# A change to a kernel

A Trainium2 kernel in Tile for eight cores. Each change is traced through the code before it is run; then its result is given, and at the end why.

## The inputs

From the reference program:

~~~python
kernel_name = 'mk_decoder_preln_d1_seqx_r8_98e28b'
~~~

The reference program's inputs, by name, type and shape, before any split over the cores:

~~~text
x: bfloat16 [64, 128, 128]
ctx_1024: bfloat16 [64, 77, 128]
L0_attn_Wqkv: bfloat16 [128, 384]
L0_attn_Wo: bfloat16 [128, 128]
L0_attn_bo: bfloat16 [128]
L0_xattn_Wq: bfloat16 [128, 128]
L0_xattn_bq: bfloat16 [128]
L0_xattn_Wk: bfloat16 [128, 128]
L0_xattn_bk: bfloat16 [128]
L0_xattn_Wv: bfloat16 [128, 128]
L0_xattn_bv: bfloat16 [128]
L0_xattn_Wo: bfloat16 [128, 128]
L0_xattn_bo: bfloat16 [128]
L0_xattn_w1: bfloat16 [64, 3]
L0_xattn_b1: bfloat16 [64]
L0_xattn_w2: bfloat16 [64, 64]
L0_xattn_b2: bfloat16 [64]
L0_xattn_w3: bfloat16 [1, 64]
L0_xattn_b3: bfloat16 [1]
L0_ffn_gate_w: bfloat16 [8, 128]
L0_ffn_w_gate: bfloat16 [512, 128]
L0_ffn_w_up: bfloat16 [512, 128]
L0_ffn_w_down: bfloat16 [128, 512]
L0_ffn_A1: bfloat16 [8, 16, 128]
L0_ffn_B1: bfloat16 [8, 512, 16]
L0_ffn_A3: bfloat16 [8, 16, 128]
L0_ffn_B3: bfloat16 [8, 512, 16]
L0_ffn_A2: bfloat16 [8, 16, 512]
L0_ffn_B2: bfloat16 [8, 128, 16]
~~~

## The kernel

This version passes the check below.

~~~python
import math
import ml_dtypes
import numpy as np
import concourse.bass as bass
import concourse.tile as tile
from concourse import mybir
from concourse.kernels.custom_comms.mesh import tile_mesh_allgather_device
BF = mybir.dt.bfloat16
F16 = mybir.dt.float16
FR = mybir.dt.float32r
I32 = mybir.dt.int32
F32 = mybir.dt.float32
U32 = mybir.dt.uint32
AF = mybir.ActivationFunctionType
OP = mybir.AluOpType
AX = mybir.AxisListType
SHARD = ("core_a", "core_b", "hbm")
NB, T, C, H, S2 = 8, 128, 128, 16, 77
G, GB = 2, 4
LO, HI = math.log(0.1), math.log(10.0)
NEG = -30000.0
SHIFT = 10.5
DMIN = 2.0 ** -10
EPS = 1e-5
RS8 = 1.0 / math.sqrt(8.0)
def input_shard_spec():
    return {"x": (SHARD, None, None), "ctx_1024": (SHARD, None, None)}
def _consts():
    p = np.arange(128)
    half = 4
    inv = 1.0 / 10000.0 ** (np.arange(half, dtype=np.float32) / half)
    t = np.arange(T, dtype=np.float32)
    fr = np.einsum("i,j->ij", t, inv).astype(np.float32)
    cos = np.repeat(np.cos(fr), 2, axis=-1)
    sin = np.repeat(np.sin(fr), 2, axis=-1)
    d = p % 8
    cosT = cos[:, d].T
    sinT = sin[:, d].T * np.where(d % 2 == 0, -1.0, 1.0)[:, None]
    maskj = (((p // 8) % 4)[:, None] == np.arange(4)[None]).astype(np.float32)
    headm = ((p // 8)[:, None] == np.arange(16)[None]).astype(np.float32)
    rowm = np.zeros((128, 16), np.float32)
    for g in range(4):
        for j in range(4):
            rowm[32 * g + j, 4 * g + j] = 1.0
    rowj = (p[:, None] % 32 == np.arange(4)[None]).astype(np.float32)
    f32 = np.concatenate([cosT, sinT, maskj, headm, rowm, rowj], axis=1).astype(np.float32)
    ident = np.eye(128)
    q, k = np.meshgrid(p, p, indexing="ij")
    mqk = np.where(q >= k, 0.0, NEG)
    sel = np.zeros((128, 4, 128))
    for j in range(4):
        sel[p % 32 == j, j, :] = -1.0
    rsum = np.zeros((128, 128))
    for r in range(128):
        rsum[:, r] = (p // 8) == 4 * (r // 32) + (r % 4)
    iota_er = np.repeat(np.arange(8), 16)[None].repeat(128, 0)
    bf = np.concatenate([ident, mqk, mqk.T, sel.reshape(128, 512), iota_er, rsum], axis=1)
    return f32, bf.astype(ml_dtypes.bfloat16)
def kernel(tc, ins, outs):
    nc = tc.nc
    ins = {k: v[tuple(slice(None) for _ in v.shape)] for k, v in ins.items()}
    out = outs[0][:, :, :]
    f32c, bfc = _consts()
    f32_d = nc.inline_tensor(f32c, name="cst_f32")
    bf_d = nc.inline_tensor(bfc, name="cst_bf16")
    mm = nc.tensor.matmul
    with (
        tc.sbuf_pool(name="const", bufs=1) as cp,
        tc.sbuf_pool(name="big", bufs=1) as bp,
        tc.sbuf_pool(name="work", bufs=2) as wp,
        tc.sbuf_pool(name="small", bufs=3) as sp,
        tc.sbuf_pool(name="ffn", bufs=4) as fp,
        tc.psum_pool(name="psS", bufs=4) as psS,
        tc.psum_pool(name="psQ", bufs=2) as psQ,
        tc.psum_pool(name="psM", bufs=2) as psM,
    ):
        def S_tile(dt=F32, shape=(128, 512)):
            return psS.tile(list(shape), dt, name="S")
        def Q_tile(shape=(128, 512), dt=F32):
            return psQ.tile(list(shape), dt, name="Q")
        def M_tile(shape, dt=F32):
            return psM.tile(list(shape), dt, name="M")
        sched = []
        def at(t, fn, *a):
            sched.append((t, len(sched), fn, a))
        def flush(upto=1e9):
            sched.sort(key=lambda e: e[:2])
            while sched and sched[0][0] < upto:
                _, _, fn, a = sched.pop(0)
                fn(*a)
        x_sb = bp.tile([128, NB, C], BF, name="x_sb")
        xr = ins["x"].rearrange("b t c -> t b c")
        nc.sync.dma_start(out=x_sb[:, 0:4], in_=xr[:, 0:4])
        cf = cp.tile([128, 296], F32, name="cf")
        nc.scalar.dma_start(out=cf[:], in_=f32_d[:, :])
        cb = cp.tile([128, 1152], BF, name="cb")
        nc.sync.dma_start(out=cb[:], in_=bf_d[:, :])
        nc.scalar.dma_start(out=x_sb[:, 4:8], in_=xr[:, 4:8])
        wqkv = cp.tile([128, 384], BF, name="wqkv")
        nc.sync.dma_start(out=wqkv[:], in_=ins["L0_attn_Wqkv"][:, :])
        wo = cp.tile([128, 128], BF, name="wo")
        nc.scalar.dma_start(out=wo[:], in_=ins["L0_attn_Wo"][:, :])
        cos, sin = cf[:, 0:128], cf[:, 128:256]
        maskj, headm, rowm = cf[:, 256:260], cf[:, 260:276], cf[:, 276:292]
        rowj = cf[:, 292:296]
        ident, mqk, mkq = cb[:, 0:128], cb[:, 128:256], cb[:, 256:384]
        sel = cb[:, 384:896].rearrange("p (j k) -> p j k", j=4)
        iota_er = cb[:, 896:1024]
        rsum = cb[:, 1024:1152]
        def bcast_load(eng, name, src, n):
            t = cp.tile([128, n], BF, name=name)
            eng.dma_start(out=t[:], in_=src.partition_broadcast(128))
            return t
        bo1 = bcast_load(nc.sync, "bo1", ins["L0_attn_bo"], 128)
        bo2 = bcast_load(nc.sync, "bo2", ins["L0_xattn_bo"], 128)
        bvb = bcast_load(nc.sync, "bvb", ins["L0_xattn_bv"], 128)
        w1b = bcast_load(nc.sync, "w1b", ins["L0_xattn_w1"].flatten(), 192)
        b3b = bcast_load(nc.sync, "b3b", ins["L0_xattn_b3"], 1)
        ctx_sb = bp.tile([S2, NB, C], BF, name="ctx_sb")
        nc.gpsimd.dma_start(out=ctx_sb[:], in_=ins["ctx_1024"].rearrange("b k c -> k b c"))
        xw = cp.tile([128, 4, 128], BF, name="xw")
        for i, n in enumerate(("Wq", "Wk", "Wv", "Wo")):
            nc.scalar.dma_start(out=xw[:, i], in_=ins["L0_xattn_" + n][:, :])
        cols = cp.tile([128, 2], BF, name="cols")
        nc.gpsimd.dma_start(out=cols[:, 0:1], in_=ins["L0_xattn_bq"].unsqueeze(1))
        nc.gpsimd.dma_start(out=cols[:, 1:2], in_=ins["L0_xattn_bk"].unsqueeze(1))
        w1n = cp.tile([64, 3], BF, name="w1n")
        nc.gpsimd.dma_start(out=w1n[:], in_=ins["L0_xattn_w1"][:, :])
        w2n = cp.tile([64, 64], BF, name="w2n")
        nc.gpsimd.dma_start(out=w2n[:], in_=ins["L0_xattn_w2"][:, :])
        bcols = cp.tile([64, 3], BF, name="bcols")
        nc.gpsimd.dma_start(out=bcols[:, 0:1], in_=ins["L0_xattn_b1"].unsqueeze(1))
        nc.gpsimd.dma_start(out=bcols[:, 1:2], in_=ins["L0_xattn_b2"].unsqueeze(1))
        nc.gpsimd.dma_start(out=bcols[:, 2:3], in_=ins["L0_xattn_w3"].rearrange("o i -> i o"))
        wgn = cp.tile([128, 4, 128], BF, name="wgn")
        nc.sync.dma_start(out=wgn[:], in_=ins["L0_ffn_w_gate"].rearrange("(p i) d -> p i d", i=4))
        wun = cp.tile([128, 4, 128], BF, name="wun")
        nc.scalar.dma_start(out=wun[:], in_=ins["L0_ffn_w_up"].rearrange("(p i) d -> p i d", i=4))
        wdn = cp.tile([128, 512], BF, name="wdn")
        nc.sync.dma_start(out=wdn[:], in_=ins["L0_ffn_w_down"][:, :])
        a2n = cp.tile([128, 512], BF, name="a2n")
        nc.scalar.dma_start(out=a2n[:], in_=ins["L0_ffn_A2"].rearrange("e r f -> (e r) f"))
        a13 = cp.tile([128, 2, 128], BF, name="a13")
        nc.sync.dma_start(out=a13[:, 0], in_=ins["L0_ffn_A1"].rearrange("e r d -> (e r) d"))
        nc.scalar.dma_start(out=a13[:, 1], in_=ins["L0_ffn_A3"].rearrange("e r d -> (e r) d"))
        b13 = cp.tile([128, 2, 8, 64], BF, name="b13")
        nc.sync.dma_start(out=b13[:, 0], in_=ins["L0_ffn_B1"].rearrange("e (p i) r -> p e (i r)", i=4))
        nc.scalar.dma_start(out=b13[:, 1], in_=ins["L0_ffn_B3"].rearrange("e (p i) r -> p e (i r)", i=4))
        b2n = cp.tile([128, 8, 16], BF, name="b2n")
        nc.sync.dma_start(out=b2n[:], in_=ins["L0_ffn_B2"].rearrange("e d r -> d e r"))
        gwn = cp.tile([8, 128], BF, name="gwn")
        nc.scalar.dma_start(out=gwn[:], in_=ins["L0_ffn_gate_w"][:, :])
        wr = cp.tile([128, 5, 128], FR, name="wr")
        nc.vector.tensor_copy(out=wr[:, 0:3], in_=wqkv[:].rearrange("p (a k) -> p a k", a=3))
        wv2 = wqkv[:, 0:256].rearrange("p (n two) -> p n two", two=2)
        wr2 = wr[:, 3:5].rearrange("p a (n two) -> p (a n) two", two=2)
        nc.vector.tensor_copy(out=wr2[:, :, 0:1], in_=wv2[:, :, 1:2])
        nc.vector.tensor_copy(out=wr2[:, :, 1:2], in_=wv2[:, :, 0:1])
        identf = cp.tile([128, 128], F32, name="identf")
        nc.scalar.copy(out=identf[:], in_=ident)
        pw = cp.tile([128, 4], F32, name="pw")
        nc.gpsimd.memset(pw[:], -0.5)
        pw2 = cp.tile([128, 2], F32, name="pw2")
        nc.gpsimd.memset(pw2[:, 0:1], 0.5)
        nc.gpsimd.memset(pw2[:, 1:2], -0.5)
        negh = cp.tile([128, 128], F16, name="negh")
        nc.gpsimd.memset(negh[:], -1.0)
        ones = cp.tile([128, 1], F16, name="ones")
        nc.gpsimd.memset(ones[:], 1.0)
        onesb = cp.tile([128, 1], BF, name="onesb")
        nc.gpsimd.memset(onesb[:], 1.0)
        identh = cp.tile([128, 128], F16, name="identh")
        wof = cp.tile([128, 128], FR, name="wof")
        selh = cp.tile([128, 4, 128], F16, name="selh")
        x1 = bp.tile([128, NB, C], F32, name="x1")
        xb = bp.tile([128, NB, C], F32, name="xb")
        x2 = bp.tile([128, NB, C], F32, name="x2")
        y = bp.tile([128, NB, C], BF, name="y")
        stats = [bp.tile([128, NB, 2], F32, name=f"mv{k}") for k in range(3)]
        rstds = [bp.tile([128, NB], F32, name=f"rstd{k}") for k in range(3)]
        grp = lambda t, g4: t[32 * g4:32 * g4 + 32]
        v3 = lambda a, n=4: a.rearrange("p (b q) -> p b q", b=n)
        bc4 = lambda a: a.unsqueeze(1).broadcast_to([128, 4, 128])
        def ln_stats(k, src, b):
            st = sp.tile([128, 6], F32, name="st")
            nc.vector.bn_stats(out=st[:], in_=src[:, b])
            nc.vector.bn_aggr(out=stats[k][:, b], in_=st[:])
        def ln_rstd(k, b0, n):
            ve = sp.tile([128, 4], F32, name="ve")
            nc.gpsimd.tensor_scalar(out=ve[:, 0:n], in0=stats[k][:, b0:b0 + n, 1], scalar1=EPS, scalar2=None, op0=OP.add)
            nc.gpsimd.tensor_tensor(out=rstds[k][:, b0:b0 + n], in0=ve[:, 0:n], in1=pw[:, 0:n], op=OP.pow)
        def ln_norm(k, src, b0, n, pt, eng):
            xn = wp.tile([128, 4, 128], F32, name="xn")
            for i in range(n):
                b = b0 + i
                eng.tensor_scalar(
                    out=xn[:, i], in0=src[:, b], scalar1=stats[k][:, b, 0:1], scalar2=rstds[k][:, b:b + 1],
                    op0=OP.subtract, op1=OP.mult)
                nc.tensor.transpose(pt[:, 128 * i:128 * i + 128], xn[:, i], identf[:])
        selfbuf = [
            (bp.tile([128, 4, 4, 128], FR, name=f"QMs{g}"), bp.tile([128, 512], FR, name=f"KTs{g}"),
             bp.tile([128, 4, 16, 18], F16, name=f"Vs{g}"), bp.tile([128, 4, 4, 128], F16, name=f"MQs{g}")) for g in range(G)]
        dmin = bp.tile([128, NB], F32, name="dmin")
        lsb = {}
        def self_ln(g):
            for i in range(4):
                ln_stats(0, x_sb, 4 * g + i)
            ln_rstd(0, 4 * g, 4)
        def self_norm(g):
            pt = M_tile([128, 512])
            ln_norm(0, x_sb, 4 * g, 4, pt, nc.vector)
            xnT = wp.tile([128, 512], FR, name="xnT")
            nc.scalar.copy(out=xnT[:], in_=pt[:])
            lsb["xnT", g] = xnT
        def self_qk(g, o):
            QM, KT, V, MQ = selfbuf[g]
            xnT = lsb["xnT", g]
            if o == 0:
                dst = wp.tile([128, 512], FR, name="QT")
                lsb["QT", g] = dst
            else:
                dst = KT
            pq = Q_tile()
            mm(pq[:], wr[:, o], xnT[:], start=True, stop=True)
            pr = Q_tile()
            mm(pr[:], wr[:, 3 + o], xnT[:], start=True, stop=True)
            t1 = wp.tile([128, 512], F32, name="t1")
            t2 = wp.tile([128, 512], F32, name="t2")
            sq = wp.tile([128, 512], BF, name="sq")
            nc.vector.tensor_tensor(out=v3(t1[:]), in0=v3(pq[:]), in1=bc4(cos), op=OP.mult)
            nc.scalar.activation(out=sq[:], in_=pq[:], func=AF.Square)
            nc.vector.tensor_tensor(out=v3(t2[:]), in0=v3(pr[:]), in1=bc4(sin), op=OP.mult)
            nc.gpsimd.tensor_tensor(out=dst[:], in0=t1[:], in1=t2[:], op=OP.add)
            pn = S_tile()
            mm(pn[:], rsum, sq[:], start=True, stop=True)
            lsb["pn", g, o] = pn
        def self_v(g):
            QM, KT, V, MQ = selfbuf[g]
            xnT = lsb["xnT", g]
            pv = M_tile([128, 4, 128])
            for i in range(4):
                mm(pv[:, i], xnT[:, 128 * i:128 * i + 128], wr[:, 2], start=True, stop=True)
            pvr = pv[:].rearrange("p b (h d) -> p b h d", h=16)
            nc.gpsimd.memset(V[:, :, :, 16:18], 1.0)
            nc.scalar.copy(out=V[:, :, :, 0:8], in_=pvr)
            nc.vector.tensor_tensor(out=V[:, :, :, 8:16], in0=pvr, in1=V[:, :, :, 0:8], op=OP.subtract)
        def self_bound(g):
            QM, KT, V, MQ = selfbuf[g]
            QT = lsb["QT", g]
            for j in range(4):
                nc.vector.tensor_scalar(out=QM[:, :, j], in0=v3(QT[:]), scalar1=maskj[:, j:j + 1], scalar2=None, op0=OP.mult)
            kq = sp.tile([128, 2], F32, name="kq")
            pn0, pn1 = lsb["pn", g, 0], lsb["pn", g, 1]
            nc.vector.tensor_reduce(out=kq[:, 0:1], in_=pn1[:], axis=AX.X, op=OP.max)
            nc.vector.tensor_reduce(out=kq[:, 1:2], in_=pn0[:], axis=AX.X, op=OP.add)
            nc.vector.tensor_scalar(out=kq[:, 1:2], in0=kq[:, 1:2], scalar1=1.0 / 512, scalar2=None, op0=OP.mult)
            rt = sp.tile([128, 2], F32, name="rt")
            nc.gpsimd.tensor_tensor(out=rt[:], in0=kq[:], in1=pw2[:], op=OP.pow)
            ab = sp.tile([128, 2], F32, name="ab")
            nc.vector.tensor_scalar(out=ab[:, 0:1], in0=rt[:, 0:1], scalar1=rt[:, 1:2], scalar2=0.505, op0=OP.mult, op1=OP.mult)
            nc.vector.tensor_scalar(out=ab[:, 1:2], in0=ab[:, 0:1], scalar1=kq[:, 1:2], scalar2=-SHIFT / RS8, op0=OP.mult, op1=OP.add)
            cT = wp.tile([128, 512], F16, name="cT")
            nc.vector.tensor_scalar(out=cT[:], in0=pn0[:], scalar1=ab[:, 0:1], scalar2=ab[:, 1:2], op0=OP.mult, op1=OP.add)
            for j in range(4):
                nc.vector.tensor_scalar(out=MQ[:, :, j], in0=v3(cT[:]), scalar1=rowj[:, j:j + 1], scalar2=None, op0=OP.mult)
        def self_max(b):
            g, i = divmod(b, 4)
            QM, KT, V, _ = selfbuf[g]
            K = KT[:, 128 * i:128 * i + 128]
            mp = wp.tile([128, 4, 32], F32, name="mps")
            nc.gpsimd.memset(mp[:], 0.0)
            for g4 in range(4):
                s = Q_tile()
                mm(s[:], ident, mqk.unsqueeze(1).broadcast_to([128, 4, 128]), start=True, stop=False, skip_group_check=True)
                for j in range(4):
                    mm(s[:, 128 * j:128 * j + 128], grp(QM, g4)[:, i, j], grp(K, g4), start=False, stop=(j == 3), skip_group_check=True)
                nc.vector.tensor_reduce(out=mp[:, g4, 0:4], in_=v3(s[:]), axis=AX.X, op=OP.max)
            pt = M_tile([128, 128])
            nc.tensor.transpose(pt[:], mp[:].rearrange("p a b -> p (a b)"), identf[:])
            mT = wp.tile([128, 128], F16, name="mT")
            nc.vector.tensor_copy(out=mT[:], in_=pt[:])
            lsb["mT", b] = mT
        def self_A(b, g4, safe=False):
            g, i = divmod(b, 4)
            QM, KT, V, MQ = selfbuf[g]
            K = KT[:, 128 * i:128 * i + 128]
            if g4 == 0:
                lsb["P", b] = wp.tile([128, 16, 128], F16, name="P")
            P = lsb["P", b]
            s = S_tile()
            if safe:
                mm(s[:], ident, mkq.unsqueeze(1).broadcast_to([128, 4, 128]), start=True, stop=False, skip_group_check=True)
            mm(s[:], grp(K, g4), grp(QM, g4)[:, i].rearrange("p j q -> p (j q)"), start=not safe, stop=False, skip_group_check=True)
            if safe:
                for j in range(4):
                    mm(s[:, 128 * j:128 * j + 128], grp(selh, g4)[:, j], grp(lsb["mT", b], g4), start=False, stop=(j == 3), skip_group_check=True)
            else:
                mm(s[:], grp(negh, g4), grp(MQ, g4)[:, i].rearrange("p j q -> p (j q)"), start=False, stop=True, skip_group_check=True)
            nc.scalar.activation(out=P[:, 4 * g4:4 * g4 + 4].rearrange("p j q -> p (j q)"), in_=s[:], func=AF.Exp, scale=RS8)
            if not safe and g4 % 2 == 1:
                Ph = P[:, 4 * g4 - 4:4 * g4 + 4]
                nc.gpsimd.affine_select(
                    out=Ph, in_=Ph, pattern=[[0, 8], [1, 128]], compare_op=OP.is_ge, fill=0.0, base=0, channel_multiplier=-1)
        def self_B(b, safe=False):
            g, i = divmod(b, 4)
            V = selfbuf[g][2]
            P = lsb["P", b]
            po = M_tile([128, 16, 18])
            for h in range(16):
                mm(po[:, h], P[:, h], V[:, i, h], start=True, stop=True)
            rec = sp.tile([128, 16], F32, name="rec")
            nc.vector.reciprocal(out=rec[:], in_=po[:, :, 16])
            ol = wp.tile([128, 16, 8], F32, name="ol")
            nc.scalar.copy(out=ol[:], in_=po[:, :, 8:16])
            nc.vector.tensor_tensor(out=ol[:], in0=po[:, :, 0:8], in1=ol[:], op=OP.add)
            if not safe:
                nc.vector.tensor_reduce(out=dmin[:, b:b + 1], in_=po[:, :, 16], axis=AX.X, op=OP.min)
            O = wp.tile([128, 16, 8], F32, name="O")
            nc.gpsimd.tensor_tensor(out=O[:], in0=ol[:], in1=rec[:].unsqueeze(2).broadcast_to([128, 16, 8]), op=OP.mult)
            lsb["O", b] = O
        def self_C(b):
            pt2 = M_tile([128, 128])
            nc.tensor.transpose(pt2[:], lsb["O", b][:].rearrange("p h d -> p (h d)"), identf[:])
            OT = wp.tile([128, 128], FR, name="OT")
            nc.scalar.copy(out=OT[:], in_=pt2[:])
            lsb["OT", b] = OT
        def self_D(b):
            py = M_tile([128, 128])
            mm(py[:], lsb["OT", b][:], wof[:], start=True, stop=True)
            nc.vector.tensor_tensor(out=x1[:, b], in0=py[:], in1=xb[:, b], op=OP.add)
            ln_stats(1, x1, b)
        xwT = cp.tile([128, 4, 128], BF, name="xwT")
        xwq = cp.tile([128, 128], FR, name="xwq")
        colsf = cp.tile([128, 2], F32, name="colsf")
        bq, bk = colsf[:, 0:1], colsf[:, 1:2]
        ctxT = bp.tile([128, NB, S2], BF, name="ctxT")
        KX = bp.tile([128, NB, S2], F16, name="KX")
        ksum = bp.tile([128, NB], F32, name="ksum")
        kbar = bp.tile([128, NB], F32, name="kbar")
        Vx = bp.tile([S2, NB, 16, 9], F16, name="Vx")
        def xprep_a():
            nc.gpsimd.tensor_copy(out=identh[:], in_=ident)
            nc.gpsimd.tensor_copy(out=wof[:], in_=wo[:])
            for g in range(G):
                nc.gpsimd.tensor_tensor(
                    out=xb[:, 4 * g:4 * g + 4], in0=x_sb[:, 4 * g:4 * g + 4],
                    in1=bo1[:].unsqueeze(1).broadcast_to([128, 4, 128]), op=OP.add)
        def xprep_b():
            ptw = Q_tile((128, 8, 128), BF)
            for i in range(4):
                nc.tensor.transpose(ptw[:, i], xw[:, i], ident)
            nc.scalar.copy(out=xwT[:], in_=ptw[:, 0:4])
            nc.gpsimd.tensor_copy(out=xwq[:], in_=xwT[:, 0])
            nc.gpsimd.tensor_copy(out=colsf[:], in_=cols[:])
            ptc = Q_tile((128, 8, 128), BF)
            for b in range(NB):
                nc.tensor.transpose(ptc[:, b, 0:S2], ctx_sb[:, b], ident[0:S2, 0:S2])
            nc.scalar.copy(out=ctxT[:], in_=ptc[:, :, 0:S2])
            nc.gpsimd.memset(Vx[:, :, :, 8:9], 1.0)
        def xprep_c(g):
            pk = Q_tile((128, 4, S2))
            mm(pk[:].rearrange("p b k -> p (b k)"), xwT[:, 1], ctxT[:, 4 * g:4 * g + 4].rearrange("p b k -> p (b k)"), start=True, stop=True)
            nc.scalar.copy(out=KX[:, 4 * g:4 * g + 4], in_=pk[:])
            nc.vector.tensor_reduce(out=ksum[:, 4 * g:4 * g + 4], in_=pk[:], axis=AX.X, op=OP.add)
            nc.vector.tensor_scalar(out=kbar[:, 4 * g:4 * g + 4], in0=ksum[:, 4 * g:4 * g + 4], scalar1=1.0 / S2, scalar2=bk, op0=OP.mult, op1=OP.add)
            pv = Q_tile((S2, 4, 128))
            for i in range(4):
                mm(pv[:, i], ctxT[:, 4 * g + i], xwT[:, 2], start=True, stop=True)
            nc.vector.tensor_tensor(
                out=Vx[:, 4 * g:4 * g + 4, :, 0:8], in0=pv[:].rearrange("p b (h d) -> p b h d", h=16),
                in1=bvb[0:S2].rearrange("p (h d) -> p h d", h=16).unsqueeze(1).broadcast_to([S2, 4, 16, 8]), op=OP.add)
        w1f = cp.tile([128, 4, 64], F32, name="w1f")
        bcf = cp.tile([64, 3], F32, name="bcf")
        b1f = cp.tile([64, 1], F32, name="b1f")
        w2T = cp.tile([64, 64], F32, name="w2T")
        w3r = cp.tile([64, 128], F32, name="w3r")
        b3f = cp.tile([128, 1], F32, name="b3f")
        lnhalf = cp.tile([128, 1], F32, name="lnhalf")
        def xprep_d():
            w1v = w1b[:].rearrange("p (o i) -> p o i", i=3)
            for idx, (i, sc) in enumerate(((0, RS8), (1, RS8 / 128.0), (2, 1.0 / (128.0 * 76.0)), (1, RS8))):
                nc.gpsimd.tensor_scalar(out=w1f[:, idx], in0=w1v[:, :, i], scalar1=sc, scalar2=None, op0=OP.mult)
            nc.gpsimd.tensor_copy(out=bcf[:], in_=bcols[:])
            w1nf = cp.tile([64, 1], F32, name="w1nf")
            nc.gpsimd.tensor_scalar(out=w1nf[:], in0=w1n[:, 2:3], scalar1=-1.0 / (77.0 * 76.0), scalar2=None, op0=OP.mult)
            nc.gpsimd.tensor_tensor(out=b1f[:], in0=w1nf[:], in1=bcf[:, 0:1], op=OP.add)
            ptw2 = Q_tile((64, 64), BF)
            nc.tensor.transpose(ptw2[:], w2n[:], ident[0:64, 0:64])
            nc.scalar.copy(out=w2T[:], in_=ptw2[:])
            nc.gpsimd.tensor_copy(out=w3r[:], in_=bcf[:, 2:3].broadcast_to([64, 128]))
            nc.gpsimd.tensor_copy(out=b3f[:], in_=b3b[:])
            nc.gpsimd.memset(lnhalf[:], math.log(0.5))
            nc.gpsimd.memset(mall[0][:], 0.0)
            nc.gpsimd.memset(mall[1][:], 0.0)
            nc.gpsimd.tensor_copy(out=selh[:], in_=sel)
        xbuf = [
            (bp.tile([128, 4, 4, 128], F16, name=f"QMx{g}"), bp.tile([128, 4, 4, 128], F16, name=f"MQ{g}"),
             bp.tile([128, 2, 4], F32, name=f"itk{g}")) for g in range(G)]
        mall = [bp.tile([128, 4, 4, 32], F32, name=f"mall{g}") for g in range(G)]
        qsum = bp.tile([128, NB], F32, name="qsum")
        sums = bp.tile([128, 2, G, 64], F32, name="sums")
        def x_ln(b0):
            ln_rstd(1, b0, 2)
        def x_q(b0):
            g, i0 = divmod(b0, 4)
            QM = xbuf[g][0]
            pt = M_tile([128, 256])
            ln_norm(1, x1, b0, 2, pt, nc.gpsimd)
            xnT = wp.tile([128, 256], FR, name="xnT2")
            nc.vector.tensor_copy(out=xnT[:], in_=pt[:])
            pq = M_tile([128, 256])
            mm(pq[:], xwq[:], xnT[:], start=True, stop=True)
            QT = wp.tile([128, 256], F16, name="QTx")
            nc.vector.tensor_scalar(out=QT[:], in0=pq[:], scalar1=bq, scalar2=None, op0=OP.add)
            nc.vector.tensor_reduce(out=qsum[:, b0:b0 + 2], in_=v3(pq[:], 2), axis=AX.X, op=OP.add)
            for j in range(4):
                nc.vector.tensor_scalar(out=QM[:, i0:i0 + 2, j], in0=v3(QT[:], 2), scalar1=maskj[:, j:j + 1], scalar2=None, op0=OP.mult)
        def x_A(b, g4):
            g, i = divmod(b, 4)
            QM = xbuf[g][0]
            s = Q_tile()
            for j in range(4):
                mm(s[:, S2 * j:S2 * j + S2], grp(QM, g4)[:, i, j], grp(KX, g4)[:, b], start=True, stop=True)
            nc.vector.tensor_reduce(out=mall[g][:, i, g4, 0:4], in_=s[:, 0:4 * S2].rearrange("p (j k) -> p j k", j=4), axis=AX.X, op=OP.max)
        def x_B(b):
            g, i = divmod(b, 4)
            MQ = xbuf[g][1]
            pt = M_tile([128, 128])
            nc.tensor.transpose(pt[:], mall[g][:, i].rearrange("p a b -> p (a b)"), identf[:])
            mT = wp.tile([128, 128], F16, name="mT")
            nc.vector.tensor_copy(out=mT[:], in_=pt[:])
            for j in range(4):
                nc.gpsimd.tensor_scalar(out=MQ[:, i, j], in0=mT[:], scalar1=rowj[:, j:j + 1], scalar2=None, op0=OP.mult)
        def x_scores(s, b, g4, Kl, Nl):
            g, i = divmod(b, 4)
            QM, MQ, _ = xbuf[g]
            mm(s, grp(Kl, g4), grp(QM, g4)[:, i].rearrange("p j q -> p (j q)"), start=True, stop=False, skip_group_check=True)
            mm(s, grp(Nl, g4), grp(MQ, g4)[:, i].rearrange("p j q -> p (j q)"), start=False, stop=True, skip_group_check=True)
        def x_C(b, g4):
            if g4 == 0:
                lsb["e", b] = wp.tile([S2, 16, 128], F16, name="e1")
            e = lsb["e", b]
            s = S_tile()
            x_scores(s[0:S2], b, g4, KX[:, b], negh[:, 0:S2])
            nc.scalar.activation(out=e[:, 4 * g4:4 * g4 + 4].rearrange("p j q -> p (j q)"), in_=s[0:S2], func=AF.Exp, scale=RS8)
        def x_C2(b):
            e = lsb["e", b]
            e2 = wp.tile([S2, 16, 128], F16, name="e2")
            nc.vector.tensor_tensor(out=e2[:], in0=e[:], in1=e[:], op=OP.mult)
            lsb["e2", b] = e2
        def x_D(b):
            g, i = divmod(b, 4)
            se = M_tile([128, 2, 16])
            for h in range(16):
                mm(se[:, 0, h:h + 1], lsb["e", b][:, h], ones[0:S2], start=True, stop=True)
            for h in range(16):
                mm(se[:, 1, h:h + 1], lsb["e2", b][:, h], ones[0:S2], start=True, stop=True)
            nc.vector.tensor_copy(out=sums[:, :, g, 16 * i:16 * i + 16], in_=se[:])
        def net_a(g):
            qs = qsum[:, 4 * g:4 * g + 4]
            qb = sp.tile([128, 4], F32, name="qb")
            nc.gpsimd.tensor_scalar(out=qb[:], in0=qs, scalar1=1.0 / 128, scalar2=bq, op0=OP.mult, op1=OP.add)
            qk = sp.tile([128, 2, 4], F32, name="qk")
            nc.gpsimd.tensor_tensor(out=qk[:, 0], in0=qb[:], in1=kbar[:, 4 * g:4 * g + 4], op=OP.mult)
            nc.gpsimd.tensor_scalar(out=qk[:, 1], in0=qb[:], scalar1=bk, scalar2=None, op0=OP.mult)
            qkm = wp.tile([128, 2, 4, 16], F32, name="qkm")
            for a in range(2):
                nc.gpsimd.tensor_tensor(
                    out=qkm[:, a], in0=qk[:, a].unsqueeze(2).broadcast_to([128, 4, 16]),
                    in1=headm.unsqueeze(1).broadcast_to([128, 4, 16]), op=OP.mult)
            rec = sp.tile([128, 64], F32, name="rec64")
            nc.vector.reciprocal(out=rec[:], in_=sums[:, 0, g])
            ent = sp.tile([128, 64], F32, name="ent")
            nc.vector.tensor_tensor(out=ent[:], in0=rec[:], in1=sums[:, 1, g], op=OP.mult)
            nc.vector.tensor_tensor(out=ent[:], in0=ent[:], in1=rec[:], op=OP.mult)
            ph = M_tile([64, 64])
            mm(ph[:], w1f[:, 1], mall[g][:, :, :, 0:4], start=True, stop=False)
            mm(ph[:], w1f[:, 0], qkm[:, 0].rearrange("p a b -> p (a b)"), start=False, stop=False)
            mm(ph[:], w1f[:, 3], qkm[:, 1].rearrange("p a b -> p (a b)"), start=False, stop=False)
            mm(ph[:], w1f[:, 2], ent[:], start=False, stop=True)
            g1 = sp.tile([64, 64], F32, name="g1")
            nc.scalar.activation(out=g1[:], in_=ph[:], func=AF.Gelu, bias=b1f[:])
            ph2 = M_tile([64, 64])
            mm(ph2[:], w2T[:], g1[:], start=True, stop=True)
            g2 = sp.tile([64, 64], F32, name="g2")
            nc.scalar.activation(out=g2[:], in_=ph2[:], func=AF.Gelu, bias=bcf[:, 1:2])
            pl = M_tile([128, 64])
            mm(pl[:], w3r[:], g2[:], start=True, stop=True)
            lt = sp.tile([128, 64], F32, name="lt")
            nc.vector.tensor_scalar(out=lt[:], in0=pl[:], scalar1=b3f[:], scalar2=LO, op0=OP.add, op1=OP.max)
            nc.vector.tensor_scalar(out=lt[:], in0=lt[:], scalar1=HI, scalar2=None, op0=OP.min)
            it = sp.tile([128, 4, 16], F32, name="it")
            nc.scalar.activation(out=it[:].rearrange("p a b -> p (a b)"), in_=lt[:], func=AF.Exp, scale=-1.0, bias=lnhalf[:])
            for a, msk in enumerate((headm, rowm)):
                itm = sp.tile([128, 4, 16], F32, name="itm")
                nc.vector.tensor_tensor(out=itm[:], in0=it[:], in1=msk.unsqueeze(1).broadcast_to([128, 4, 16]), op=OP.mult)
                nc.vector.tensor_reduce(out=xbuf[g][2][:, a], in_=itm[:], axis=AX.X, op=OP.add)
        xb2 = bp.tile([128, NB, C], F32, name="xb2")
        def x2_bias(g):
            nc.gpsimd.tensor_tensor(
                out=xb2[:, 4 * g:4 * g + 4], in0=x1[:, 4 * g:4 * g + 4],
                in1=bo2[:].unsqueeze(1).broadcast_to([128, 4, 128]), op=OP.add)
        def x2_K(b):
            g, i = divmod(b, 4)
            itk = xbuf[g][2]
            K2 = wp.tile([128, S2], F16, name="K2")
            nc.vector.tensor_scalar(out=K2[:], in0=KX[:, b], scalar1=itk[:, 0, i:i + 1], scalar2=None, op0=OP.mult)
            N2 = wp.tile([128, S2], F16, name="N2")
            nc.vector.tensor_scalar(out=N2[:], in0=negh[:, 0:S2], scalar1=itk[:, 1, i:i + 1], scalar2=None, op0=OP.mult)
            lsb["K2", b] = (K2, N2)
        def x2_A(b, g4):
            if g4 == 0:
                lsb["P2", b] = wp.tile([128, 16, 128], F16, name="P")[0:S2]
            P = lsb["P2", b]
            s = S_tile()
            x_scores(s[0:S2], b, g4, *lsb["K2", b])
            nc.scalar.activation(out=P[:, 4 * g4:4 * g4 + 4].rearrange("p j q -> p (j q)"), in_=s[0:S2], func=AF.Exp)
        def x2_B(b):
            P = lsb["P2", b]
            po = M_tile([128, 16, 9])
            for h in range(16):
                mm(po[:, h], P[:, h], Vx[:, b, h], start=True, stop=True)
            rec = sp.tile([128, 16], F32, name="rec")
            nc.vector.reciprocal(out=rec[:], in_=po[:, :, 8])
            O = wp.tile([128, 16, 8], F16, name="O2")
            nc.vector.tensor_tensor(out=O[:], in0=po[:, :, 0:8], in1=rec[:].unsqueeze(2).broadcast_to([128, 16, 8]), op=OP.mult)
            lsb["O", b] = O
        def x2_C(b):
            pt2 = M_tile([128, 128], F16)
            nc.tensor.transpose(pt2[:], lsb["O", b][:].rearrange("p h d -> p (h d)"), identh[:])
            OT = wp.tile([128, 128], F16, name="OT2")
            nc.scalar.copy(out=OT[:], in_=pt2[:])
            lsb["OT", b] = OT
        def x2_D(b):
            py = M_tile([128, 128])
            mm(py[:], lsb["OT", b][:], xwT[:, 3], start=True, stop=True)
            nc.vector.tensor_tensor(out=x2[:, b], in0=py[:], in1=xb2[:, b], op=OP.add)
            ln_stats(2, x2, b)
        wgu = cp.tile([128, 8, 128], BF, name="wgu")
        wda = cp.tile([128, 8, 128], BF, name="wda")
        b13T = cp.tile([128, 8, 128], BF, name="b13T")
        mscT = cp.tile([128, 3, 128], BF, name="mscT")
        gwT = cp.tile([128, 8], F32, name="gwT")
        b13c = cp.tile([128, 2, 4, 8, 16], BF, name="b13c")
        def trans8(dst, srcs):
            pt = Q_tile((128, 8, 128), BF)
            for k, s in enumerate(srcs):
                nc.tensor.transpose(pt[:, k], s, ident)
            nc.scalar.copy(out=dst[:], in_=pt[:, 0:len(srcs)])
        def fprep(k):
            sf = lambda t, i: t[:].rearrange("p (f i) -> p i f", i=4)[:, i]
            if k == 0:
                trans8(wgu, [wgn[:, i] for i in range(4)] + [wun[:, i] for i in range(4)])
            if k == 1:
                trans8(wda, [sf(wdn, i) for i in range(4)] + [sf(a2n, i) for i in range(4)])
            if k == 2:
                for a in range(2):
                    nc.gpsimd.tensor_copy(out=b13c[:, a], in_=b13[:, a].rearrange("p e (i r) -> p i e r", i=4))
            if k == 3:
                trans8(b13T, [b13c[:, a, i].rearrange("p e r -> p (e r)") for a in range(2) for i in range(4)])
            if k == 4:
                trans8(mscT, [a13[:, 0], a13[:, 1], b2n[:].rearrange("p e r -> p (e r)")])
                ptg = Q_tile((128, 8), BF)
                nc.tensor.transpose(ptg[:], gwn[:], ident[0:8, 0:8])
                nc.scalar.copy(out=gwT[:], in_=ptg[:])
        ffn = [dict(
            xT=bp.tile([128, 512], BF, name=f"xT{g}"), mk=bp.tile([128, 2, 512], BF, name=f"mk{g}"),
            u=[bp.tile([128, 2, 512], BF, name=f"u{g}{a}") for a in range(2)], rw=bp.tile([128, 2, 4], F32, name=f"rw{g}")) for g in range(G)]
        def f_ln(g):
            ln_rstd(2, 4 * g, 4)
        def f_pre(g):
            F = ffn[g]
            pt = M_tile([128, 512])
            ln_norm(2, x2, 4 * g, 4, pt, nc.vector)
            xT = F["xT"]
            nc.scalar.copy(out=xT[:], in_=pt[:])
            xTf = wp.tile([128, 512], F32, name="t1")
            nc.vector.tensor_copy(out=xTf[:], in_=pt[:])
            pl = M_tile([128, 4, 8])
            for t in range(4):
                mm(pl[:, t], xTf[:, 128 * t:128 * t + 128], gwT[:], start=True, stop=True)
            lg = sp.tile([128, 4, 8], F32, name="lg")
            nc.vector.tensor_copy(out=lg[:], in_=pl[:])
            mx = sp.tile([128, 4, 8], F32, name="mx")
            ix = sp.tile([128, 4, 8], U32, name="ix")
            for t in range(4):
                nc.vector.max(out=mx[:, t], in_=lg[:, t])
                nc.vector.max_index(out=ix[:, t], in_max=mx[:, t], in_values=lg[:, t])
            ixf = sp.tile([128, 4, 2], F32, name="ixf")
            nc.vector.tensor_copy(out=ixf[:], in_=ix[:, :, 0:2])
            dl = sp.tile([128, 4], F32, name="dl")
            nc.vector.tensor_tensor(out=dl[:], in0=mx[:, :, 1], in1=mx[:, :, 0], op=OP.subtract)
            th = sp.tile([128, 4], F32, name="th")
            nc.scalar.activation(out=th[:], in_=dl[:], func=AF.Tanh, scale=0.5)
            rw = F["rw"]
            nc.vector.tensor_scalar(out=rw[:, 0], in0=th[:], scalar1=-0.5, scalar2=0.5, op0=OP.mult, op1=OP.add)
            nc.vector.tensor_scalar(out=rw[:, 1], in0=th[:], scalar1=0.5, scalar2=0.5, op0=OP.mult, op1=OP.add)
            pm = M_tile([128, 2, 4, 128], BF)
            for s in range(2):
                for t in range(4):
                    oh = sp.tile([128, 128], BF, name="oh")
                    nc.vector.tensor_scalar(out=oh[:], in0=iota_er, scalar1=ixf[:, t, s:s + 1], scalar2=2.0, op0=OP.is_equal, op1=OP.mult)
                    nc.tensor.transpose(pm[:, s, t], oh[:], ident)
            mk = F["mk"]
            nc.scalar.copy(out=mk[:], in_=pm[:].rearrange("p s t k -> p s (t k)"))
            md = wp.tile([128, 512], BF, name="md")
            nc.vector.tensor_tensor(out=md[:], in0=mk[:, 1], in1=mk[:, 0], op=OP.subtract)
            for a in range(2):
                pu = M_tile([128, 512])
                mm(pu[:], mscT[:, a], xT[:], start=True, stop=True)
                u = F["u"][a]
                nc.vector.tensor_tensor(out=u[:, 0], in0=pu[:], in1=mk[:, 0], op=OP.mult)
                nc.vector.tensor_tensor(out=u[:, 1], in0=pu[:], in1=md[:], op=OP.mult)
        def f_h(q, c):
            g, hf = divmod(q, 2)
            F = ffn[g]
            r = slice(256 * hf, 256 * hf + 256)
            s = S_tile(shape=(128, 2, 256))
            lsb["h", q, c] = s
            for a in range(2):
                mm(s[:, a], wgu[:, 4 * a + c], F["xT"][:, r], start=(a == 0), stop=False, skip_group_check=True)
                mm(s[:, a], b13T[:, 4 * a + c], F["u"][a][:, 0, r], start=False, stop=True, skip_group_check=True)
        def f_hd(q, c):
            g, hf = divmod(q, 2)
            F = ffn[g]
            r = slice(256 * hf, 256 * hf + 256)
            s = lsb["h", q, c]
            for a in range(2):
                mm(s[:, a], b13T[:, 4 * a + c], F["u"][a][:, 1, r], start=False, stop=True, skip_group_check=True)
        def f_act(q, c, k):
            s = lsb["h", q, c]
            sl = fp.tile([128, 256], BF, name="sl")
            nc.scalar.activation(out=sl[:], in_=s[:, 0], func=AF.Silu)
            act = fp.tile([128, 256], BF, name="act")
            nc.vector.tensor_tensor(out=act[:], in0=sl[:], in1=s[:, 1], op=OP.mult)
            lsb["act", q, c, k] = act
        def f_down(q, c, k):
            if c == 0 and k == 0:
                lsb["z", q] = Q_tile((128, 2, 256))
                lsb["o", q] = M_tile([128, 2, 2, 128])
            z, o, act = lsb["z", q], lsb["o", q], lsb["act", q, c, k]
            first = c == 0 and k == 0
            mm(z[:, k], wda[:, 4 + c], act[:], start=first, stop=(c == 3), skip_group_check=True)
            for t in range(2):
                mm(o[:, k, t], act[:, 128 * t:128 * t + 128], wda[:, c], start=(first and t == 0), stop=False, skip_group_check=True)
        def f_out(q):
            g, hf = divmod(q, 2)
            F = ffn[g]
            r = slice(256 * hf, 256 * hf + 256)
            z, o = lsb["z", q], lsb["o", q]
            zm = wp.tile([128, 2, 256], BF, name="zm")
            nc.vector.tensor_tensor(out=zm[:], in0=z[:], in1=F["mk"][:, :, r], op=OP.mult)
            for k in range(2):
                for t in range(2):
                    mm(o[:, k, t], zm[:, k, 128 * t:128 * t + 128], mscT[:, 2], start=False, stop=True, skip_group_check=True)
            for t in range(2):
                b = 2 * q + t
                tt = 2 * hf + t
                tmp = wp.tile([128, 128], F32, name="ytmp")
                nc.vector.scalar_tensor_tensor(out=tmp[:], in0=o[:, 0, t], scalar=F["rw"][:, 0, tt:tt + 1], in1=x2[:, b], op0=OP.mult, op1=OP.add)
                nc.vector.scalar_tensor_tensor(out=y[:, b], in0=o[:, 1, t], scalar=F["rw"][:, 1, tt:tt + 1], in1=tmp[:], op0=OP.mult, op1=OP.add)
        def do_flag():
            okd = sp.tile([128, NB], BF, name="okd")
            nc.vector.tensor_scalar(out=okd[:], in0=dmin[:], scalar1=DMIN, scalar2=None, op0=OP.is_ge)
            pok = M_tile([8, 1])
            mm(pok[:], okd[:], onesb[:], start=True, stop=True)
            bad = sp.tile([8, 1], BF, name="bad")
            nc.vector.tensor_scalar(out=bad[:], in0=pok[:], scalar1=127.5, scalar2=None, op0=OP.is_ge)
            pok2 = M_tile([1, 1])
            mm(pok2[:], bad[:], onesb[0:8], start=True, stop=True)
            flag = cp.tile([1, 1], I32, name="flag")
            nc.vector.tensor_copy(out=flag[:], in_=pok2[:])
            lsb["flag"] = flag
        def x1_chain(b, t):
            for g4 in range(4):
                at(t + 0.45 * g4, x_A, b, g4)
            at(t + 2.3, x_B, b)
            for g4 in range(4):
                at(t + 4.4 + 0.5 * g4, x_C, b, g4)
            at(t + 6.6, x_C2, b)
            at(t + 8.0, x_D, b)
        def x2_chain(b, t):
            at(t - 0.5, x2_K, b)
            for g4 in range(4):
                at(t + 0.5 * g4, x2_A, b, g4)
            at(t + 2.7, x2_B, b)
            at(t + 3.9, x2_C, b)
            at(t + 4.7, x2_D, b)
        def self_chain(b, t):
            for g4 in range(4):
                at(t + 0.5 * g4, self_A, b, g4)
            at(t + 3.6, self_B, b)
            at(t + 5.2, self_C, b)
            at(t + 6.0, self_D, b)
        def emit_main():
            for g in range(G):
                t = 4.0 * g
                at(t + 0.0, self_ln, g)
                at(t + 0.5, self_norm, g)
                at(t + 1.0, self_qk, g, 1)
                at(t + 1.5, self_qk, g, 0)
                at(t + 2.0, self_v, g)
                at(t + 2.5, self_bound, g)
            at(2.7, xprep_a)
            at(6.9, xprep_b)
            at(7.0, xprep_c, 0)
            at(7.1, xprep_c, 1)
            at(7.2, xprep_d)
            T0 = 8.0
            ts = [T0 + 2.0 * b if b < 4 else T0 + 8.0 + 3.0 * (b - 4) for b in range(NB)]
            for b in range(NB):
                self_chain(b, ts[b])
            tx = {}
            for pr in range(4):
                ready = ts[2 * pr + 1] + 6.8
                at(ready, x_ln, 2 * pr)
                at(ready + 1.4, x_q, 2 * pr)
                for k in range(2):
                    b = 2 * pr + k
                    tx[b] = max(ready + 3.4, tx.get(b - 1, 0) + 3.6)
                    x1_chain(b, tx[b])
            at(ts[7] + 6.5, do_flag)
            n0 = tx[3] + 9.3
            at(n0, net_a, 0)
            at(n0 + 0.1, x2_bias, 0)
            t2 = {b: n0 + 6.0 + 3.0 * b for b in range(4)}
            n1 = tx[7] + 9.3
            at(n1, net_a, 1)
            at(n1 + 0.1, x2_bias, 1)
            for b in range(4, 8):
                t2[b] = max(n1 + 6.0, t2[3] + 3.0) + 2.2 * (b - 4)
            for b in range(NB):
                x2_chain(b, t2[b])
            for k in range(5):
                at(n0 + 1.0 + 2.0 * k, fprep, k)
            return n1 + 0.2, t2
        def emit_safe():
            for b in range(NB):
                self_max(b)
                for g4 in range(4):
                    self_A(b, g4, True)
                self_B(b, True)
                self_C(b)
                self_D(b)
            for pr in range(4):
                x_ln(2 * pr)
                x_q(2 * pr)
                for b in (2 * pr, 2 * pr + 1):
                    for g4 in range(4):
                        x_A(b, g4)
                    x_B(b)
                    for g4 in range(4):
                        x_C(b, g4)
                    x_C2(b)
                    x_D(b)
            for g in range(G):
                net_a(g)
                x2_bias(g)
            for b in range(4):
                x2_K(b)
                for g4 in range(4):
                    x2_A(b, g4)
                x2_B(b)
                x2_C(b)
                x2_D(b)
        ALL = {mybir.EngineType.PE, mybir.EngineType.Activation, mybir.EngineType.DVE, mybir.EngineType.Pool}
        with tc.manual_schedule(engines=ALL):
            cut, t2 = emit_main()
            late = [b for b in range(NB) if t2[b] >= cut]
            flush(cut)
            nsafe = nc.values_load(lsb["flag"][0:1, 0:1], min_val=0, max_val=NB)
            early = [e for e in sched if e[2] in (x2_A, x2_B, x2_C, x2_D) and e[3][0] < 4]
            sched[:] = [e for e in sched if e not in early]
            for e in sorted(early, key=lambda e: e[:2]):
                e[2](*e[3])
            with tc.If(nsafe < NB):
                emit_safe()
            base = t2[7] + 5.5
            at(t2[3] + 6.0, f_ln, 0)
            at(t2[3] + 7.5, f_pre, 0)
            at(base, f_ln, 1)
            at(base + 1.5, f_pre, 1)
            units = [(q, c) for q in range(4) for c in range(4)]
            t = base + 2.0
            for n, (q, c) in enumerate(units):
                tn = t + 1.3 * n
                if q >= 2 and n >= 8:
                    tn += 0.0
                at(tn, f_h, q, c)
                at(tn + 0.6, f_act, q, c, 0)
                at(tn + 1.95, f_hd, q, c)
                at(tn + 2.0, f_act, q, c, 1)
                at(tn + 3.0, f_down, q, c, 0)
                at(tn + 3.1, f_down, q, c, 1)
                if c == 3:
                    at(tn + 3.2, f_out, q)
            flush()
        y_d = nc.dram_tensor("y_d", [128, NB * C], BF)
        every = nc.dram_tensor("every", [8, 128, NB * C], BF)
        nc.sync.dma_start(out=y_d[:, :], in_=y[:].rearrange("p b c -> p (b c)"))
        tile_mesh_allgather_device(tc, every[:, :, :], y_d[:, :], replica_groups=[list(range(8))])
        for r in range(8):
            (nc.sync, nc.scalar)[r % 2].dma_start(
                out=out[8 * r:8 * r + 8].rearrange("b t c -> t b c"), in_=every[r].rearrange("p (b c) -> p b c", b=NB))
~~~

## The check

Each version is built for the chip and then run in the instruction-level simulator with its race detector on. The run must end, and the outputs must be finite and agree with the reference within bounds. A version can fail by a data race, a semaphore race, a deadlock, NaN or inf, wrong values, a read of memory that it has not written, or a refusal by the build. The simulator fills memory that was never written with NaN and refuses most reads of bytes that still belong to an earlier tile. Tile gives a tile its slot at its first write; tiles of one tag take their slots in the order in which the code first writes them, while other ready work may be reordered; a deadlock over slots is found when the kernel is built. The race detector takes semaphore waits and drains, with what follows from them, as order. Queue order serves between TensorE's matmuls and transposes, except in the row-tile case below; on another engine it does not order a compute instruction's write after an earlier compute instruction's read, whatever the distance. It also counts as data races, when nothing orders them, two engines on one PSUM bank and 32-partition quadrant, reads included; two matmuls from different row tiles of one tiling mode into one bank and quadrant; and two Pool instructions in which different Q7 cores both read or both write the same 16 partitions, the cores being counted from each operand's start partition. A wait on an engine's compute instruction covers its earlier compute instructions. Most reads of SBUF or PSUM bytes last written under another tensor's name are refused, padding included.

## Change 1, to the kernel above

~~~diff
--- before.py
+++ after.py
@@ -163,6 +163,9 @@
         pw2 = cp.tile([128, 2], F32, name="pw2")
         nc.gpsimd.memset(pw2[:, 0:1], 0.5)
         nc.gpsimd.memset(pw2[:, 1:2], -0.5)
+        keep = cp.tile([128, 512], BF, name="keep")
+        nc.gpsimd.memset(keep[:], 1.0)
+        nc.gpsimd.memset(keep[:].rearrange("p (b q) -> p b q", b=4)[:, :, 0:1], 0.0)
         negh = cp.tile([128, 128], F16, name="negh")
         nc.gpsimd.memset(negh[:], -1.0)
         ones = cp.tile([128, 1], F16, name="ones")
@@ -233,7 +236,10 @@
             nc.gpsimd.tensor_tensor(out=dst[:], in0=t1[:], in1=t2[:], op=OP.add)
             pn = S_tile()
             mm(pn[:], rsum, sq[:], start=True, stop=True)
-            lsb["pn", g, o] = pn
+            n2 = wp.tile([128, 512], F32, name="n2")
+            acc = sp.tile([128, 1], F32, name="nacc")
+            nc.scalar.activation(out=n2[:], in_=pn[:], func=AF.Copy, accum_out=acc[:])
+            lsb["n2", g, o] = (n2, acc[:])
         def self_v(g):
             QM, KT, V, MQ = selfbuf[g]
             xnT = lsb["xnT", g]
@@ -249,18 +255,20 @@
             QT = lsb["QT", g]
             for j in range(4):
                 nc.vector.tensor_scalar(out=QM[:, :, j], in0=v3(QT[:]), scalar1=maskj[:, j:j + 1], scalar2=None, op0=OP.mult)
-            kq = sp.tile([128, 2], F32, name="kq")
-            pn0, pn1 = lsb["pn", g, 0], lsb["pn", g, 1]
-            nc.vector.tensor_reduce(out=kq[:, 0:1], in_=pn1[:], axis=AX.X, op=OP.max)
-            nc.vector.tensor_reduce(out=kq[:, 1:2], in_=pn0[:], axis=AX.X, op=OP.add)
-            nc.vector.tensor_scalar(out=kq[:, 1:2], in0=kq[:, 1:2], scalar1=1.0 / 512, scalar2=None, op0=OP.mult)
+            (nk, ks), (nq, qs) = lsb["n2", g, 1], lsb["n2", g, 0]
+            r2 = sp.tile([128, 2], F32, name="r2")
+            rq = sp.tile([128, 1], F32, name="rq")
+            nc.vector.reciprocal(out=rq[:], in_=qs)
+            nc.vector.tensor_scalar(out=r2[:], in0=rq[:].broadcast_to([128, 2]), scalar1=ks, scalar2=None, op0=OP.mult)
             rt = sp.tile([128, 2], F32, name="rt")
-            nc.gpsimd.tensor_tensor(out=rt[:], in0=kq[:], in1=pw2[:], op=OP.pow)
+            nc.gpsimd.tensor_tensor(out=rt[:], in0=r2[:], in1=pw2[:], op=OP.pow)
+            pk = wp.tile([128, 512], F32, name="t1")
+            nc.vector.tensor_tensor_scan(out=pk[:], data0=keep[:], data1=nk[:], initial=0.0, op0=OP.mult, op1=OP.max)
             ab = sp.tile([128, 2], F32, name="ab")
-            nc.vector.tensor_scalar(out=ab[:, 0:1], in0=rt[:, 0:1], scalar1=rt[:, 1:2], scalar2=0.505, op0=OP.mult, op1=OP.mult)
-            nc.vector.tensor_scalar(out=ab[:, 1:2], in0=ab[:, 0:1], scalar1=kq[:, 1:2], scalar2=-SHIFT / RS8, op0=OP.mult, op1=OP.add)
+            nc.vector.tensor_scalar(out=ab[:], in0=rt[:], scalar1=0.505, scalar2=None, op0=OP.mult)
+            nc.vector.tensor_scalar(out=nq[:], in0=nq[:], scalar1=ab[:, 0:1], scalar2=-SHIFT / RS8, op0=OP.mult, op1=OP.add)
             cT = wp.tile([128, 512], F16, name="cT")
-            nc.vector.tensor_scalar(out=cT[:], in0=pn0[:], scalar1=ab[:, 0:1], scalar2=ab[:, 1:2], op0=OP.mult, op1=OP.add)
+            nc.vector.scalar_tensor_tensor(out=cT[:], in0=pk[:], scalar=ab[:, 1:2], in1=nq[:], op0=OP.mult, op1=OP.add)
             for j in range(4):
                 nc.vector.tensor_scalar(out=MQ[:, :, j], in0=v3(cT[:]), scalar1=rowj[:, j:j + 1], scalar2=None, op0=OP.mult)
         def self_max(b):
~~~

### Trace

1. The diff, hunk by hunk.
 - Constants: `keep`, [128, 512] BF in `cp`. GpSimd sets it to 1.0, then sets columns 0, 128, 256, 384 to 0.0.
 - `self_qk`: ScalarE copies `pn` (tag S) to `n2` (`wp`, 2 slots, F32) and its row sum to `nacc` (`sp`, 3 slots). `lsb` now carries SBUF tiles.
 - `self_bound`: `kq` goes; `r2` and `rq` come; a scan writes `pk` under tag `t1`; `nq` is rewritten in place; `cT` becomes a `scalar_tensor_tensor`.

2. Who writes each new name before its first read? `keep` is written by two memsets over all 512 columns, and Tile tracks the overlap. `n2` and `acc` are written by the one activation. `rq` comes from the reciprocal of `qs`, and both columns of `r2` from the broadcast `rq`. Both columns of `rt`, and then of `ab`, are whole writes. `pk` is fully written by the scan. `pw2` still holds (0.5, -0.5). No unwritten read appears.

3. Does the index order match? `lsb["n2", g, 1]` is the key side and is unpacked as `(nk, ks)`; index 0 is the query side, `(nq, qs)`. The schedule runs `self_qk, g, 1` at t=1.0, `self_qk, g, 0` at 1.5 and the bound at 2.5, so both entries exist.

4. Slots. For g=0, `n2` takes slot 0 (o=1) and slot 1 (o=0). The bound at 2.5 reads both. g=1 starts at 5.0 and takes slot 0 again, after the readers in code order. `nacc` uses slots 0, 1 for g=0 and 2, 1 for g=1; slot 1 was last read by the earlier bound. For `t1`, g=0 writes o=1 to slot 0, o=0 to slot 1 and `pk` to slot 0, whose earlier tile was released by the GpSimd add making `dst`. For g=1, o=1 goes to slot 1, o=0 to slot 0 after `cT` has read `pk`, and `pk` to slot 1; `xTf` follows much later. Every release precedes the next claim in code order, so no slot cycle forms.

5. PSUM. Formerly `pn` was held until the bound. Now its only reader is the copy issued right after the matmul, so tag S is freed earlier. The copy waits on the matmul, and no second engine reads that bank. The removed VectorE reads of `pn0` and `pn1` carried waits on TensorE; the new reads of `n2` wait on ScalarE instead, through tile tracking.

6. Operand legality. The scan has both inputs in SBUF from partition 0, and BF beside F32 is one dtype per stream. The `scalar_tensor_tensor` has two SBUF inputs and an SBUF scalar, all starting in quadrant 0. `ks` is F32 [128, 1]. The accumulator output is F32, so no low-precision sum arises. GpSimd touches no PSUM. The in-place `nq` write has exactly the same range as its read; the Trainium skill warns about partial overlaps in two-port modes, which this is not.

7. Space, in bytes per partition, padded to 32. Const with `keep`: 32,928. Big: 96,992 (of which `selfbuf` 33,280, `xbuf` 16,448, `ffn` dicts 14,400). Work: 32,320 per slot plus 2,048 for `n2` makes 34,368, twice 68,736. Small: 2,944 by 3 is 8,832. The `ffn` pool: 2 × 512 × 4 = 4,096. The sum is 211,584. The Trainium skill's SBUF page gives 224 KiB less 16 KiB, about 212,992. The margin is about 1,200 bytes. Any SBUF use inside `tile_mesh_allgather_device` is not printed; on the printed tiles it fits.

8. The arithmetic. r = ks/qs, and `rt` = (√r, 1/√r). `nq` becomes 0.505·√r·|q|² − SHIFT/RS8. The scan computes state = max(keep·state, |k|²); at column 128·b the zero resets it, so `pk[t]` is the largest |k|² over tokens 0..t of that batch. Then `cT` = 0.505(√r|q|² + pk/√r) − SHIFT/RS8. By the mean inequality the first part is at least 1.01·|q|·max|k| over the allowed keys. For t=0 of batch 0 the maximum is |k₀|²; at column 127 it covers the whole batch; at 128 it restarts. Softmax is unchanged by a per-query shift, so the result agrees.

9. What of keys after the query? The bound no longer covers them, and `self_A` takes the exponential before `affine_select` removes them. Could P, an F16 tile, overflow? That needs exp above 65504, i.e. an exponent above 11.09, so (q·k) must exceed the bound by 0.59/RS8, about 1.67. Formerly the maximum over all keys kept this at 10.5. With query 0 and |q|², |k₀|² near 8 the bound is 8.08, and a future q·k of 9.75 would overflow. With entries near 0.25, |q|² is about 0.5 and q·k near 2 would be extreme, so none would. The weight scale lies in the reference, which is not printed.

10. If such an infinity arose, `affine_select` chooses `fill` where key exceeds query, so `self_B` would receive 0.0; the masked region is exactly the uncovered region. The remaining exposure is a simulator objection to an intermediate infinity. Nothing printed fixes that.

11. Does the fallback still work? `dmin` comes from the row sums in `po`. The tighter early bound raises early denominators; the new scale ks/qs uses mean key size instead of the maximum, which loosens some rows a little. Failing rows go to `emit_safe`, which reads `selfbuf` QM, KT and V only, all unchanged.

12. Weighing: order, slots, names and operands close, and the bound is sound on every kept entry. The riskiest new access is the exponential of future keys, closed for the output by the `affine_select` with `fill=0.0`; an F16 overflow before it (E) is possible at large weights. The second risk is the space margin of about 1,200 bytes (H). Neither follows from the printed lines, so a pass is the forecast.

Verdict before the run: it passes the check (chance of passing: 66 in 100).

### Result

The version produced NaN or inf.

~~~text
concourse.bass_interp.WorkerFailure: Worker process crashed during simulation: 1 (exit code 1), 2 (exit code 1), 3 (exit code 1), 4 (exit code 1), 5 (exit code 1), 6 (exit code 1), 7 (exit code 1), 8 (exit code 1)
Worker 1 raised bass_rust.NonfiniteError: P_501 has 14 nonfinite elements, 0.01068115234375%
(The other workers' errors are in this exception's `raised`, and on stderr.)
~~~

## Trying a fix

Steps 9 and 10 found it. In `P_501`, 14 nonfinite elements at 0.01068115234375% make 131,072 elements, the 128 × 8 × 128 view `Ph` that `affine_select` reads before filling; the prefix scan `pk` exposes future keys. A repair must cap those scores before the F16 exponential.

~~~diff
--- before.py
+++ after.py
@@ -305,4 +305,5 @@
             else:
                 mm(s[:], grp(negh, g4), grp(MQ, g4)[:, i].rearrange("p j q -> p (j q)"), start=False, stop=True, skip_group_check=True)
+                nc.vector.tensor_scalar(out=s[:], in0=s[:], scalar1=11.0 / RS8, scalar2=None, op0=OP.min)
             nc.scalar.activation(out=P[:, 4 * g4:4 * g4 + 4].rearrange("p j q -> p (j q)"), in_=s[:], func=AF.Exp, scale=RS8)
             if not safe and g4 % 2 == 1:
~~~

After the cap the exponent is at most 11, and exp(11) is about 59,874, below 65,504. Allowed keys stay near 10.5 or lower, so only entries that `affine_select` replaces should change. The in-place F32 write covers one PSUM bank between the last matmul and ScalarE, which Tile orders; no new tile or space is needed. The remaining risk is a hidden value error, or `dmin` sending the run into `emit_safe`. Chance of passing: 86 in 100.

The patched version passed the check.

The pass bears out an overflow of the F16 exponential; that it lay in scores that `affine_select` discards follows from the bound, which still holds every allowed key near 10.5 or lower. The patched version was not run on a chip. The cap removes the overflow, since each early exponent is now at most 11 before the F16 write, and the causal scan stays, which still leaves later keys out of the bound. A cap is not the only repair: masking before the exponential would do as well. It gives up the direct step from the last matmul to ScalarE: VectorE now stands between them on each early score tile. The `safe` branch masks before its exponential and needs no cap.

## Why change 1 failed

An exponential written to F16 must stay below 65504, an exponent of 11.09, for every entry, also for those masked only afterwards. The check lists NaN or inf without limiting it to the outputs. Before the change, `nc.vector.tensor_reduce(out=kq[:, 0:1], in_=pn1[:], axis=AX.X, op=OP.max)` covered all keys, later ones included.

On a chip only the checker objects: `fill=0.0` replaces exactly the entries with key after query, the only ones left uncovered (not run).

The trace in hindsight. Steps 9 and 10 reached the mechanism and then waived it. Step 9 offered "With entries near 0.25" with no printed support; the weight scale is not printed, so the safe case was assumed. The printed headroom, 0.59 in the exponent, and the many early queries facing later keys spoke for an overflow.

Step 10 said "Nothing printed fixes that" of an intermediate infinity. The printed check names "NaN or inf" among the failures without limiting it to the outputs, so the exposure should have been weighed as a failure. Step 12 repeated the error by taking the output as the measure.

Recounted, 1.67, 8.08 and 9.75 hold. The space risk (H) did not occur: the failing version built and ran, and the patched version adds no tile.

To carry over. When an upper bound on scores before an F16 exponential is narrowed to the causal keys, check the entries that are masked only after the exponential: they can still overflow, and the simulator's nonfinite check sees them even if a later select discards them.
